# Raw Bass attention and feed-forward kernel: order of the VectorE work at the end of each pair, where the second layer norm meets the pipelined feed-forward

A Trainium2 kernel in raw Bass, reviewed for correctness before it was run.

## The reference

~~~python
import numpy as np
import jax
import jax.numpy as jnp
def _softmax(x, axis=-1):
    return jax.nn.softmax(x, axis=axis)
def _gelu(x):
    return jax.nn.gelu(x, approximate=True)
def _silu(x):
    return jax.nn.silu(x)
def _sigmoid(x):
    return jax.nn.sigmoid(x)
def _layernorm(x, axis=-1, eps=1e-05):
    m = jnp.mean(x, axis=axis, keepdims=True)
    v = jnp.var(x, axis=axis, keepdims=True)
    return (x - m) / jnp.sqrt(v + eps)
def _scatter_add(tgt, idx, src, axis=0):
    return tgt.at[idx].add(src)
def _segment_sum(src, seg, n):
    return jax.ops.segment_sum(src, seg, n)
kernel_name = 'mk_xattn_ffn_d1_seqx_r4_418a57'
def setup_inputs(seed: int=0):
    np.random.seed(seed)
    _w = jnp.asarray
    def _rec_inputs():
        import jax
        import jax.numpy as jnp
        _rk = jax.random.key(seed)
        x = -0.0003929 + 0.9999 * jax.random.normal(jax.random.fold_in(_rk, 1), (16, 256, 512), jnp.float32)
        _lenS = 256 - jax.random.randint(jax.random.fold_in(_rk, 7), (16,), 0, max(1, 256 // 4) + 1, jnp.int32)
        _lenS2 = 256 - jax.random.randint(jax.random.fold_in(_rk, 8), (16,), 0, max(1, 256 // 4) + 1, jnp.int32)
        _ctx_2048P = jax.random.normal(jax.random.fold_in(_rk, 11), (16, 16, 512), jnp.float32)
        _ctx_2048c = jax.random.dirichlet(jax.random.fold_in(_rk, 511), 0.3 * jnp.ones((16,), jnp.float32), (16, 256))
        _ctx_2048t = jnp.einsum('bsk,bkd->bsd', _ctx_2048c, _ctx_2048P)
        _ctx_2048t = _ctx_2048t * jax.lax.rsqrt(jnp.mean(jnp.square(_ctx_2048t)) + 1e-12) * 0.953939
        ctx_2048 = 2.81802e-05 + 1.00001 * (_ctx_2048t + 0.3 * jax.random.normal(jax.random.fold_in(_rk, 611), (16, 256, 512), jnp.float32))
        return (x, ctx_2048)
    x, ctx_2048 = _rec_inputs()
    def _L0_xattn_setup():
        import jax, jax.numpy as jnp
        import numpy as np
        HIDDEN = 512
        NUM_HEADS = 16
        HEAD_DIM = HIDDEN // NUM_HEADS
        CHUNK = 256
        SCALE = HEAD_DIM ** (-0.5)
        def _chunked_causal_attention(q, k, v):
            B, H, S, D = q.shape
            n_chunks = S // CHUNK
            kc = k.reshape(B, H, n_chunks, CHUNK, D).transpose(2, 0, 1, 3, 4)
            vc = v.reshape(B, H, n_chunks, CHUNK, D).transpose(2, 0, 1, 3, 4)
            j0s = jnp.arange(n_chunks) * CHUNK
            q_idx = jnp.arange(S)[:, None]
            k_off = jnp.arange(CHUNK)[None, :]
            out0 = jnp.zeros_like(q)
            m0 = jnp.full((B, H, S, 1), -jnp.inf, dtype=q.dtype)
            s0 = jnp.zeros((B, H, S, 1), dtype=q.dtype)
            def step(carry, inputs):
                out, m, s = carry
                kj, vj, j0 = inputs
                scores = jnp.einsum('bhqd,bhkd->bhqk', q, kj) * SCALE
                causal = j0 + k_off > q_idx
                scores = jnp.where(causal[None, None], -jnp.inf, scores)
                chunk_max = scores.max(axis=-1, keepdims=True)
                new_m = jnp.maximum(m, chunk_max)
                exp_old = jnp.exp(m - new_m)
                exp_c = jnp.exp(scores - new_m)
                new_s = s * exp_old + exp_c.sum(axis=-1, keepdims=True)
                out = out * (s / new_s) * exp_old + jnp.einsum('bhqk,bhkd->bhqd', exp_c / new_s, vj)
                return ((out, new_m, new_s), None)
            (out, _, _), _ = jax.lax.scan(step, (out0, m0, s0), (kc, vc, j0s))
            return out
        key = jax.random.key(seed)
        kq, kk, kv = jax.random.split(key, 3)
        B, S = (2, 1024)
        return {'query': jax.random.normal(kq, (B, S, HIDDEN), dtype=jnp.float32), 'key': jax.random.normal(kk, (B, S, HIDDEN), dtype=jnp.float32), 'value': jax.random.normal(kv, (B, S, HIDDEN), dtype=jnp.float32)}
    _L0_xattn_all = _L0_xattn_setup()
    _L0_xattn_in = {k: v for k, v in _L0_xattn_all.items() if k in ()}
    del _L0_xattn_all
    def _L0_ffn_setup():
        import jax, jax.numpy as jnp
        import numpy as np
        DIM_IN = 512
        DIM_HIDDEN = 2048
        key = jax.random.key(seed)
        k_x, k_g, k_u, k_d = jax.random.split(key, 4)
        s_in = 1.0 / np.sqrt(DIM_IN)
        s_hid = 1.0 / np.sqrt(DIM_HIDDEN)
        x = jax.random.normal(k_x, (4, 512, DIM_IN), dtype=jnp.float32)
        w_gate = jax.random.uniform(k_g, (DIM_HIDDEN, DIM_IN), jnp.float32, -s_in, s_in)
        w_up = jax.random.uniform(k_u, (DIM_HIDDEN, DIM_IN), jnp.float32, -s_in, s_in)
        w_down = jax.random.uniform(k_d, (DIM_IN, DIM_HIDDEN), jnp.float32, -s_hid, s_hid)
        return {'x': x, 'w_gate': w_gate, 'w_up': w_up, 'w_down': w_down}
    _L0_ffn_all = _L0_ffn_setup()
    _L0_ffn_in = {k: v for k, v in _L0_ffn_all.items() if k in ('w_gate', 'w_up', 'w_down')}
    del _L0_ffn_all
    return {'x': x, 'ctx_2048': ctx_2048, 'L0_ffn_w_gate': _L0_ffn_in['w_gate'], 'L0_ffn_w_up': _L0_ffn_in['w_up'], 'L0_ffn_w_down': _L0_ffn_in['w_down']}
def reference(x, ctx_2048, L0_ffn_w_gate, L0_ffn_w_up, L0_ffn_w_down):
    import jax
    import jax.numpy as jnp
    def _L0_xattn_ref(query, key, value):
        import jax, jax.numpy as jnp
        import numpy as np
        HIDDEN = 512
        NUM_HEADS = 16
        HEAD_DIM = HIDDEN // NUM_HEADS
        CHUNK = 256
        SCALE = HEAD_DIM ** (-0.5)
        def _chunked_causal_attention(q, k, v):
            B, H, S, D = q.shape
            n_chunks = S // CHUNK
            kc = k.reshape(B, H, n_chunks, CHUNK, D).transpose(2, 0, 1, 3, 4)
            vc = v.reshape(B, H, n_chunks, CHUNK, D).transpose(2, 0, 1, 3, 4)
            j0s = jnp.arange(n_chunks) * CHUNK
            q_idx = jnp.arange(S)[:, None]
            k_off = jnp.arange(CHUNK)[None, :]
            out0 = jnp.zeros_like(q)
            m0 = jnp.full((B, H, S, 1), -jnp.inf, dtype=q.dtype)
            s0 = jnp.zeros((B, H, S, 1), dtype=q.dtype)
            def step(carry, inputs):
                out, m, s = carry
                kj, vj, j0 = inputs
                scores = jnp.einsum('bhqd,bhkd->bhqk', q, kj) * SCALE
                causal = j0 + k_off > q_idx
                scores = jnp.where(causal[None, None], -jnp.inf, scores)
                chunk_max = scores.max(axis=-1, keepdims=True)
                new_m = jnp.maximum(m, chunk_max)
                exp_old = jnp.exp(m - new_m)
                exp_c = jnp.exp(scores - new_m)
                new_s = s * exp_old + exp_c.sum(axis=-1, keepdims=True)
                out = out * (s / new_s) * exp_old + jnp.einsum('bhqk,bhkd->bhqd', exp_c / new_s, vj)
                return ((out, new_m, new_s), None)
            (out, _, _), _ = jax.lax.scan(step, (out0, m0, s0), (kc, vc, j0s))
            return out
        B, S, _ = query.shape
        q = query.reshape(B, S, NUM_HEADS, HEAD_DIM).transpose(0, 2, 1, 3)
        k = key.reshape(B, S, NUM_HEADS, HEAD_DIM).transpose(0, 2, 1, 3)
        v = value.reshape(B, S, NUM_HEADS, HEAD_DIM).transpose(0, 2, 1, 3)
        out = _chunked_causal_attention(q, k, v)
        return out.transpose(0, 2, 1, 3).reshape(B, S, HIDDEN)
    def _L0_ffn_ref(x, w_gate, w_up, w_down):
        import jax, jax.numpy as jnp
        import numpy as np
        DIM_IN = 512
        DIM_HIDDEN = 2048
        gate = jnp.einsum('bsd,hd->bsh', x, w_gate)
        up = jnp.einsum('bsd,hd->bsh', x, w_up)
        gated = jax.nn.silu(gate) * up
        return jnp.einsum('bsh,dh->bsd', gated, w_down)
    x = x + _L0_xattn_ref(_layernorm(x, axis=-1), ctx_2048, ctx_2048)
    x = x + _L0_ffn_ref(_layernorm(x, axis=-1), L0_ffn_w_gate, L0_ffn_w_up, L0_ffn_w_down)
    return x
_drawn_inputs = setup_inputs
def setup_inputs(seed=0):
    import zlib
    import numpy as np
    out = dict(_drawn_inputs(seed))
    spreads = {}
    factors = {}
    for name, (base, spread) in spreads.items():
        noise = np.random.default_rng([zlib.crc32(name.encode()), seed]).standard_normal(out[name].shape)
        drawn = base * np.exp(spread * noise) if base else spread * noise
        out[name] = jnp.asarray(drawn.astype(out[name].dtype))
    for name, factor in factors.items():
        out[name] = (out[name] * factor).astype(out[name].dtype)
    return out
~~~

## The kernel before

This version deadlocked:

~~~text
DeadlockException: Deadlock detected!
simulate(): machine quiescent with 19 timeline(s) still parked — deadlock:
  core 0 I-3023: parked on DeviceAcquire { device: Engine { engine: PE, component: WAIT_STAGE }, role: OTHER, parts: DeviceParts { mask: 65535, mode: 0 } }
  core 0 I-3023: parked on SemWait { wait: SyncWait { sync_type: semaphore, id: 129, ant_name: Some("y_normed"), wait_mode: sem_ge_reg, wait_value: None, wait_reg: Some("PE_tmp_1792") }, receive_overhead_ns: 29 }
  core 0 I-3024: parked on DeviceAcquire { device: Engine { engine: PE, component: WAIT_STAGE }, role: OTHER, parts: DeviceParts { mask: 65535, mode: 0 } }
  core 0 I-3025: parked on DeviceAcquire { device: Engine { engine: PE, component: WAIT_STAGE }, role: OTHER, parts: DeviceParts { mask: 65535, mode: 0 } }
  core 0 I-3026: parked on DeviceAcquire { device: Engine { engine: PE, component: WAIT_STAGE }, role: OTHER, parts: DeviceParts { mask: 65535, mode: 0 } }
  core 0 I-3027: parked on DeviceAcquire { device: Engine { engine: PE, component: WAIT_STAGE }, role: OTHER, parts: DeviceParts { mask: 65535, mode: 0 } }
  core 0 I-3028: parked on DeviceAcquire { device: Engine { engine: PE, component: WAIT_STAGE }, role: OTHER, parts: DeviceParts { mask: 65535, mode: 0 } }
  core 0 I-3030: parked on DeviceAcquire { device: Engine { engine: PE, component: WAIT_STAGE }, role: OTHER, parts: DeviceParts { mask: 65535, mode: 0 } }
[cut]
~~~

~~~python
from contextlib import ExitStack
import concourse.bass as bass
from concourse import mybir
F32 = mybir.dt.float32
F32R = mybir.dt.float32r
BF16 = mybir.dt.bfloat16
F16 = mybir.dt.float16
ALU = mybir.AluOpType
ACT = mybir.ActivationFunctionType
AX = mybir.AxisListType
P = 128
HEADS, HD = 16, 32
EPS = 1e-5
SCALE = HD ** -0.5
NEG = -3.0e38
P_SCALE = 2.0 ** 15
VP = HD + 1
T_PAIR = 4
H_PAIR = 2 * HEADS
FILLS = H_PAIR // 4
LAG_T, LAG_V = 1, 2
MM_TICK = 16
PARTS = ((0, 6), (6, 11), (11, 16))
STACK_INC = 16 * 12
USES = FILLS + T_PAIR
INPUT_NORM = {9: 1, 25: 2}
VALUES = {2: (0, 1), 12: (1, 0), 18: (1, 1), 28: (2, 0)}
Y_STATS = {(21, 2): 0, (33, 2): 1}
Y_NORM = {(33, 1): 0, (34, 1): 1, (34, 2): 2, (35, 1): 3}
Y_TURNED = {(34, 0): 0, (34, 1): 1, (35, 1): 2, (35, 2): 3}
Y_LO = {(34, 2): 0, (35, 0): 1, (35, 1): 2, (35, 2): 3}
def feed_forward_order(h_tiles, groups, kd):
    order = []
    per = h_tiles // groups
    for g in range(groups + 1):
        for i in range(per if g < groups else 0):
            j = g * per + i
            order += [("gate", j, 0, c) for c in range(3 * kd)]
            if i == 0 and g > 0:
                order += [("down", g - 1, t, c) for t in range(T_PAIR) for c in range(3 * per)]
            order += [("up", j, 0, c) for c in range(3 * kd)]
    order += [("down", groups - 1, t, c) for t in range(T_PAIR) for c in range(3 * per)]
    return order
def build(nc, x, ctx, gu_w, dn_w, out):
    batches, seq, dim = x.shape
    h_tiles = gu_w.shape[0]
    kd = dim // P
    groups = dn_w.shape[0]
    per = h_tiles // groups
    pairs = batches // 2
    assert seq == 2 * P and dim == HEADS * HD == 4 * P and batches % 2 == 0 and per == 2
    order = feed_forward_order(h_tiles, groups, kd)
    ticks = len(order) // MM_TICK
    assert ticks * MM_TICK == len(order) and ticks >= H_PAIR + LAG_V
    ends = {}
    for n, (kind, a, b, c) in enumerate(order):
        if c == (3 * kd if kind != "down" else 3 * per) - 1:
            part = next(i for i, (lo, hi) in enumerate(PARTS) if lo <= n % MM_TICK < hi)
            ends.setdefault((n // MM_TICK, part), []).append((kind, a, b))
    x_pair = x.rearrange("(i b) (t p) d -> i p (b t) d", b=2, p=P)
    out_pair = out.rearrange("(i b) (t p) d -> i p (b t) d", b=2, p=P)
    x_batch = x.rearrange("b (t p) d -> b p t d", p=P)
    ctx_batch = ctx.rearrange("b (t p) d -> b p t d", p=P)
    with ExitStack() as stack:
        def sb(name, shape, dt=F32):
            return stack.enter_context(nc.sbuf_tensor(name, shape, dt))
        def ps(name, shape=(P, 512), dt=F32):
            return stack.enter_context(nc.psum_tensor(name, list(shape), dt))
        def sem(name):
            return stack.enter_context(nc.semaphore(name))
        gu_hi = sb("gu_hi", [P, h_tiles, 2, kd, P], F32R)
        dn_hi = sb("dn_hi", [P, h_tiles, dim], F32R)
        gu_raw = sb("gu_raw", [P, 2, kd, P])
        dn_raw = sb("dn_raw", [P, per, dim])
        gu_lo = sb("gu_lo", [P, 2, 2, kd, P], F32R)
        dn_lo = sb("dn_lo", [P, per, dim], F32R)
        yt_hi = sb("yt_hi", [P, kd, T_PAIR * P], F32R)
        yt_lo = sb("yt_lo", [P, kd, T_PAIR * P], F32R)
        h_hi = sb("h_hi", [P, per, T_PAIR * P], F32R)
        h_lo = sb("h_lo", [P, per, T_PAIR * P], F32R)
        h_full = sb("h_full", [P, 2, T_PAIR * P])
        x_ffn = sb("x_ffn", [P, T_PAIR, dim])
        x_att = sb("x_att", [P, T_PAIR, dim])
        x_in = sb("x_in", [P, 2, dim])
        ctx_in = sb("ctx_in", [P, 2, dim])
        split = sb("split", [P, 4, 2 * P], F32R)
        stacks = sb("stacks", [P, 2, 4, 2, 2 * P], F32R)
        v_parts = sb("v_parts", [P, 2, HEADS, 3, VP], BF16)
        v_rest = sb("v_rest", [P, 2, HEADS // 2, HD])
        probs = sb("probs", [P, 2, 3 * P])
        pt_hi = sb("pt_hi", [P, 2, 3 * P], F16)
        pt_lo = sb("pt_lo", [P, 2, 3 * P], F16)
        heads_out = sb("heads_out", [P, 2, 4, VP])
        quotient = sb("quotient", [P, 2, 4])
        y_in = sb("y_in", [P, dim])
        neg_max = sb("neg_max", [P, 2, 2])
        in_stats, y_stats = sb("in_stats", [P, 2, 6]), sb("y_stats", [P, 2, 6])
        in_moments, y_moments = sb("in_moments", [P, 2, 2]), sb("y_moments", [P, T_PAIR, 2])
        in_var, y_var = sb("in_var", [P, 2]), sb("y_var", [P, T_PAIR])
        in_rstd, y_rstd = sb("in_rstd", [P, 2]), sb("y_rstd", [P, T_PAIR])
        minus_half = sb("minus_half", [P, 2])
        mask = sb("mask", [P, 2 * P])
        ident = sb("ident", [P, P])
        gate_ps, up_ps = ps("gate_ps"), ps("up_ps")
        down_ps = [ps("down_ps0"), ps("down_ps1")]
        score_ps, pt_ps, pv_ps, turn_ps = ps("score_ps"), ps("pt_ps"), ps("pv_ps"), ps("turn_ps")
        x_in_loaded, ctx_loaded, x_att_loaded = sem("x_in_loaded"), sem("ctx_loaded"), sem("x_att_loaded")
        x_ffn_loaded, out_stored = sem("x_ffn_loaded"), sem("out_stored")
        gu_loaded, dn_loaded = sem("gu_loaded"), sem("dn_loaded")
        stack_loaded = [sem("stack_loaded0"), sem("stack_loaded1")]
        scores_done, pt_done, pv_done, turned = sem("scores_done"), sem("pt_done"), sem("pv_done"), sem("turned")
        gate_done, up_done, down_done = sem("gate_done"), sem("up_done"), sem("down_done")
        masked, pt_lo_done, pv_reduced = sem("masked"), sem("pt_lo_done"), sem("pv_reduced")
        quotient_done, heads_scaled, x_att_added = sem("quotient_done"), sem("heads_scaled"), sem("x_att_added")
        in_stats_done, in_moments_done, in_var_done, in_normed = (
            sem("in_stats_done"), sem("in_moments_done"), sem("in_var_done"), sem("in_normed"))
        y_stats_done, y_moments_done, y_var_done, y_normed = (
            sem("y_stats_done"), sem("y_moments_done"), sem("y_var_done"), sem("y_normed"))
        turn_lo_done = sem("turn_lo_done")
        gate_free, up_free, down_free = sem("gate_free"), sem("up_free"), sem("down_free")
        exp_done, pt_hi_done, turn_hi_done = sem("exp_done"), sem("pt_hi_done"), sem("turn_hi_done")
        tanh_done, h_hi_done = sem("tanh_done"), sem("h_hi_done")
        v1_done, v2_done, gu_hi_done, dn_hi_done = sem("v1_done"), sem("v2_done"), sem("gu_hi_done"), sem("dn_hi_done")
        zeroed, consts_ready = sem("zeroed"), sem("consts_ready")
        in_rstd_done, y_rstd_done = sem("in_rstd_done"), sem("y_rstd_done")
        v_rest_done, v_ready = sem("v_rest_done"), sem("v_ready")
        h_lo_done, gu_lo_done, dn_lo_done = sem("h_lo_done"), sem("gu_lo_done"), sem("dn_lo_done")
        sp_passed, dve_passed = sem("sp_passed"), sem("dve_passed")
        block = stack.enter_context(nc.Block())
        def starts(i, k=0):
            return isinstance(i, int) and i == 0 and k == 0
        def row(array, i):
            if isinstance(i, int):
                return array[i]
            names = "abcd"[:len(array.shape) - 1]
            return array[bass.ds(i, 1)].rearrange(f"z {' '.join(names)} -> (z a) {' '.join(names[1:])}")
        def fill_at(t, more):
            return t // 4 + 1 if t % 4 == 0 and t < (H_PAIR if more else H_PAIR - 4) else None
        def fill_use(i, g):
            return USES * i + g
        def y_use(i, tile, more):
            return USES * i + (FILLS + 1 if more else FILLS) + tile
        def gates_ended(t, part):
            before = (t, part - 1) if part else (t - 1, 2)
            return [a for kind, a, _ in ends.get(before, []) if kind == "gate"]
        @block.sync
        def _(sp):
            def load_batch(i, b):
                n = 2 * i + b
                if not starts(i, b):
                    sp.wait_ge(turned, USES * i + 4 * b)
                    sp.sem_inc(sp_passed, 1)
                    sp.wait_ge(v_ready, 2 * n)
                    sp.sem_inc(sp_passed, 1)
                sp.dma_start(x_in[:], row(x_batch, n)).then_inc(x_in_loaded, 16)
                sp.dma_start(ctx_in[:], row(ctx_batch, n)).then_inc(ctx_loaded, 16)
            def fill_stack(i, g):
                sp.wait_ge(turn_lo_done, fill_use(i, g) + 1)
                sp.sem_inc(sp_passed, 1)
                if not (isinstance(i, int) and FILLS * i + g < 2):
                    sp.wait_ge(scores_done, H_PAIR * i + 4 * (g - 1))
                for r, parts in enumerate((slice(0, 3, 2), slice(0, 4, 3), slice(1, 3, 1))):
                    for j in range(4):
                        sp.dma_start(stacks[HD * r:HD * r + HD, g % 2, j, :, :].bitcast(F32),
                                     split[HD * j:HD * j + HD, parts, :].bitcast(F32)).then_inc(stack_loaded[g % 2], 16)
            def load_gu(j):
                sp.dma_start(gu_raw[:], gu_w[j]).then_inc(gu_loaded, 16)
            def load_dn(k):
                sp.dma_start(dn_raw[:], dn_w[k]).then_inc(dn_loaded, 16)
            def hand_over(i):
                sp.wait_ge(y_normed, T_PAIR * i)
                sp.dma_start(x_ffn[:], x_att[:]).then_inc(x_ffn_loaded, 16)
            def load_pair(i):
                if not starts(i):
                    sp.wait_ge(x_ffn_loaded, 16 * i)
                    sp.sem_inc(sp_passed, 1)
                sp.dma_start(x_att[:], row(x_pair, i)).then_inc(x_att_loaded, 16)
            def attention(i, t, more):
                if fill_at(t, more) is not None:
                    fill_stack(i, fill_at(t, more))
                if t == 8:
                    load_batch(i, 1)
                if t == 24 and more:
                    load_batch(i, 2)
            def feed_forward(i, t, last):
                for part in range(3):
                    for kind, a, b in ends.get((t, part), []):
                        if kind == "up" and not (last and a + 3 >= h_tiles):
                            sp.wait_ge(gu_lo_done, h_tiles * (i - 1) + a + 3)
                            load_gu((a + 3) % h_tiles)
                        if kind == "down" and b == T_PAIR - 1 and not (last and a + 2 >= groups):
                            sp.wait_ge(dn_lo_done, groups * (i - 1) + a + 2)
                            load_dn((a + 2) % groups)
            def store(i):
                for tile in range(T_PAIR):
                    sp.wait_ge(down_free, 2 + groups * T_PAIR * i - T_PAIR + tile + 1)
                    sp.sem_inc(sp_passed, 1)
                    sp.dma_start(row(out_pair, i - 1)[:, tile, :], x_ffn[:, tile, :]).then_inc(out_stored, 16)
                sp.wait_ge(out_stored, 16 * T_PAIR * i)
                sp.sem_inc(sp_passed, 1)
            load_batch(0, 0)
            load_gu(0)
            load_dn(0)
            load_pair(0)
            fill_stack(0, 0)
            for t in range(ticks):
                attention(0, t, True)
                if t + 1 < h_tiles + 3:
                    if t + 1 <= h_tiles:
                        sp.wait_ge(gu_hi_done, t + 1)
                    else:
                        sp.wait_ge(gu_lo_done, t + 1 - h_tiles)
                    load_gu((t + 1) % h_tiles)
                if t % 2 == 1 and t // 2 + 1 < groups + 2:
                    if t // 2 + 1 <= groups:
                        sp.wait_ge(dn_hi_done, t // 2 + 1)
                    else:
                        sp.wait_ge(dn_lo_done, t // 2 + 1 - groups)
                    load_dn((t // 2 + 1) % groups)
            def pair(i, more):
                hand_over(i)
                load_pair(i)
                for t in range(ticks):
                    attention(i, t, more)
                    feed_forward(i, t, False)
                store(i)
            with sp.Fori(1, pairs - 1) as i:
                pair(i, True)
            pair(pairs - 1, False)
            hand_over(pairs)
            for t in range(ticks):
                feed_forward(pairs, t, True)
            store(pairs)
        @block.tensor
        def _(pe):
            def turn_qk(i, g):
                if g % 4 == 0:
                    pe.wait_ge(in_normed, 2 * (2 * i + g // 4) + 2)
                    pe.wait_ge(ctx_loaded, 16 * (2 * i + g // 4) + 16)
                if not starts(i, g):
                    pe.wait_ge(turn_lo_done, fill_use(i, g))
                c = (g % 4) * P
                for n, source in enumerate((x_in, ctx_in)):
                    for tile in range(2):
                        mm = pe.transpose(turn_ps[:, (2 * n + tile) * P:(2 * n + tile + 1) * P],
                                          source[:, tile, c:c + P], ident[:])
                mm.then_inc(turned, 1)
            def scores(i, t):
                if t % 4 == 0:
                    pe.wait_ge(stack_loaded[t // 4 % 2], STACK_INC * (FILLS // 2 * i + t // 8 + 1))
                if not starts(i, t):
                    pe.wait_ge(masked, 2 * (H_PAIR * i + t))
                s = stacks[0:3 * HD, t // 4 % 2, t % 4]
                for tile in range(2):
                    mm = pe.matmul(score_ps[:, tile * 2 * P:(tile + 1) * 2 * P],
                                   s[:, 0, tile * P:(tile + 1) * P], s[:, 1, :], start=True, stop=True)
                mm.then_inc(scores_done, 1)
            def turn_probs(i, t):
                pe.wait_ge(exp_done, 2 * (H_PAIR * i + t) + 2)
                if not starts(i, t):
                    pe.wait_ge(pt_lo_done, H_PAIR * i + t)
                for n in range(3):
                    mm = pe.transpose(pt_ps[:, n * P:(n + 1) * P], probs[:, t % 2, n * P:(n + 1) * P], ident[:])
                mm.then_inc(pt_done, 1)
            def values(i, t):
                if t % 8 == 0:
                    pe.wait_ge(v_ready, 4 * i + t // 8 + 1)
                pe.wait_ge(pt_lo_done, H_PAIR * i + t + 1)
                if not starts(i, t):
                    pe.wait_ge(pv_reduced, H_PAIR * i + t)
                for tile, blocks in enumerate((((0, 0),), ((1, 0), (2, 1)))):
                    for n, (b, keys) in enumerate(blocks):
                        for part in (pt_hi, pt_lo):
                            mm = pe.matmul(pv_ps[:, tile * 3 * VP:(tile + 1) * 3 * VP],
                                           part[:, t % 2, b * P:(b + 1) * P],
                                           v_parts[:, keys, t % HEADS].rearrange("p a v -> p (a v)"),
                                           start=(n == 0 and part is pt_hi),
                                           stop=(n == len(blocks) - 1 and part is pt_lo))
                mm.then_inc(pv_done, 1)
            def turn_y(i, tile, more):
                pe.wait_ge(y_normed, T_PAIR * i + tile + 1)
                if tile != 1:
                    pe.wait_ge(turn_lo_done, y_use(i, tile, more) - (1 if tile else 0))
                for k in range(kd):
                    mm = pe.transpose((turn_ps, score_ps)[tile % 2][:, k * P:(k + 1) * P],
                                      y_in[:, k * P:(k + 1) * P], ident[:])
                mm.then_inc(turned, 1)
            def product(i, n):
                kind, a, b, c = order[n]
                if kind == "down":
                    hh, term = divmod(c, 3)
                    if c == 0:
                        pe.wait_ge(down_free, groups * T_PAIR * (i - 1) + a * T_PAIR + b + 1)
                    if b == 0 and c == 0:
                        pe.wait_ge(dn_lo_done, groups * (i - 1) + a + 1)
                    if b == 0 and term == 0:
                        pe.wait_ge(h_lo_done, 2 + h_tiles * (i - 1) + per * a + hh + 1)
                    mm = pe.matmul(down_ps[b % 2][:], (h_lo if term == 1 else h_hi)[:, hh, b * P:(b + 1) * P],
                                   dn_lo[:, hh] if term == 2 else dn_hi[:, per * a + hh],
                                   start=(c == 0), stop=(c == 3 * per - 1))
                    if c == 3 * per - 1:
                        mm.then_inc(down_done, 1)
                    return
                u = 0 if kind == "gate" else 1
                k, term = divmod(c, 3)
                if c == 0:
                    pe.wait_ge((gate_free, up_free)[u], h_tiles * (i - 1) + a + 1)
                if c == 0 and u == 0:
                    pe.wait_ge(gu_lo_done, h_tiles * (i - 1) + a + 1)
                mm = pe.matmul((gate_ps, up_ps)[u][:],
                               gu_lo[:, a % 2, u, k] if term == 2 else gu_hi[:, a, u, k],
                               (yt_lo if term == 1 else yt_hi)[:, k, :], start=(c == 0), stop=(c == 3 * kd - 1))
                if c == 3 * kd - 1:
                    mm.then_inc((gate_done, up_done)[u], 1)
            def pair(i, attend=True, feed=True, more=True):
                if feed:
                    pe.wait_ge(turn_lo_done, USES * i + 1 if more else USES * i)
                for t in range(ticks):
                    for part, (lo, hi) in enumerate(PARTS):
                        if attend and part == 0 and t < H_PAIR:
                            scores(i, t)
                        if attend and part == 0 and fill_at(t, more) is not None:
                            turn_qk(i, fill_at(t, more))
                        if attend and part == 1 and 0 <= t - LAG_T < H_PAIR:
                            turn_probs(i, t - LAG_T)
                        if attend and part == 2 and 0 <= t - LAG_V < H_PAIR:
                            values(i, t - LAG_V)
                        if attend and (t, part) in Y_TURNED:
                            turn_y(i, Y_TURNED[t, part], more)
                        if feed:
                            for n in range(MM_TICK * t + lo, MM_TICK * t + hi):
                                product(i, n)
            pe.wait_ge(consts_ready, 3)
            turn_qk(0, 0)
            pair(0, feed=False)
            pe.wait_ge(gu_hi_done, h_tiles)
            pe.wait_ge(dn_hi_done, groups)
            with pe.Fori(1, pairs - 1) as i:
                pair(i)
            pair(pairs - 1, more=False)
            pair(pairs, attend=False, more=False)
        @block.vector
        def _(dve):
            def input_norm(i, b):
                n = 2 * i + b
                dve.wait_ge(x_in_loaded, 16 * n + 16)
                for tile in range(2):
                    dve.bn_stats(in_stats[:, tile, :], x_in[:, tile, :]).then_inc(in_stats_done, 1)
                dve.wait_ge(in_stats_done, 2 * n + 2)
                dve.sem_inc(dve_passed, 1)
                for tile in range(2):
                    dve.bn_aggr(in_moments[:, tile, :], in_stats[:, tile, :]).then_inc(in_moments_done, 1)
                dve.wait_ge(in_moments_done, 2 * n + 2)
                dve.tensor_scalar(in_var[:], in_moments[:, :, 1], EPS, None, ALU.add).then_inc(in_var_done, 1)
                dve.wait_ge(in_rstd_done, n + 1)
                for tile in range(2):
                    dve.tensor_scalar(x_in[:, tile, :], x_in[:, tile, :], in_moments[:, tile, 0:1],
                                      in_rstd[:, tile:tile + 1], ALU.subtract, ALU.mult).then_inc(in_normed, 1)
            def y_stats_of(i, half):
                dve.wait_ge(x_att_added, FILLS * i + 4 * half + 4)
                for tile in range(2):
                    dve.bn_stats(y_stats[:, tile, :], x_att[:, 2 * half + tile, :]).then_inc(y_stats_done, 1)
                dve.wait_ge(y_stats_done, 4 * i + 2 * half + 2)
                dve.sem_inc(dve_passed, 1)
                for tile in range(2):
                    dve.bn_aggr(y_moments[:, 2 * half + tile, :], y_stats[:, tile, :]).then_inc(y_moments_done, 1)
                dve.wait_ge(y_moments_done, 4 * i + 2 * half + 2)
                dve.tensor_scalar(y_var[:, 2 * half:2 * half + 2], y_moments[:, 2 * half:2 * half + 2, 1], EPS, None, ALU.add).then_inc(y_var_done, 1)
            def y_norm(i, tile, more):
                if tile % 2 == 0:
                    dve.wait_ge(y_rstd_done, 2 * i + tile // 2 + 1)
                if tile:
                    dve.wait_ge(turned, y_use(i, tile, more))
                dve.tensor_scalar(y_in[:], x_att[:, tile, :], y_moments[:, tile, 0:1],
                                  y_rstd[:, tile:tile + 1], ALU.subtract, ALU.mult).then_inc(y_normed, 1)
            def mask_scores(i, t):
                dve.wait_ge(scores_done, H_PAIR * i + t + 1)
                if not (isinstance(i, int) and H_PAIR * i + t < 2):
                    dve.wait_ge(pt_done, H_PAIR * i + t - 1)
                dve.sem_inc(dve_passed, 1)
                for tile, (lo, hi, m) in enumerate(((0, P, P), (P, 3 * P, 0))):
                    dve.tensor_tensor_reduce(probs[:, t % 2, lo:hi], score_ps[:, tile * 2 * P:tile * 2 * P + hi - lo],
                                             mask[:, m:], -SCALE, -NEG, ALU.add, ALU.min,
                                             neg_max[:, t % 2, tile:tile + 1]).then_inc(masked, 1)
            def split_qk_lo(i, g):
                use = fill_use(i, g)
                dve.wait_ge(turn_hi_done, use + 1)
                dve.tensor_tensor(split[:, 1:4:2, :], turn_ps[:].rearrange("p (a n) -> p a n", a=2),
                                  split[:, 0:4:2, :].bitcast(F32), ALU.subtract).then_inc(turn_lo_done, 1)
            def split_y_lo(i, tile, more):
                dve.wait_ge(turn_hi_done, y_use(i, tile, more) + 1)
                cols = slice(tile * P, (tile + 1) * P)
                dve.tensor_tensor(yt_lo[:, :, cols], (turn_ps, score_ps)[tile % 2][:].rearrange("p (k n) -> p k n", k=kd),
                                  yt_hi[:, :, cols].bitcast(F32), ALU.subtract).then_inc(turn_lo_done, 1)
            def split_probs_lo(i, t):
                dve.wait_ge(pt_hi_done, H_PAIR * i + t + 1)
                dve.scalar_tensor_tensor(out=pt_lo[:, t % 2, :], in0=pt_ps[:, 0:3 * P], scalar=P_SCALE,
                                         in1=pt_hi[:, t % 2, :], op0=ALU.mult, op1=ALU.subtract
                                         ).then_inc(pt_lo_done, 1)
            def collect_head(i, t):
                dve.wait_ge(pv_done, H_PAIR * i + t + 1)
                if t % 4 == 0 and not starts(i, t):
                    dve.wait_ge(x_att_added, FILLS * i + t // 4)
                dve.tensor_reduce(heads_out[:, :, t % 4, :],
                                  pv_ps[:, 0:6 * VP].rearrange("p (q a v) -> p q v a", q=2, a=3),
                                  AX.X, ALU.add).then_inc(pv_reduced, 1)
                if t % 4 < 3:
                    return
                g = t // 4
                dve.wait_ge(pv_reduced, H_PAIR * i + t + 1)
                dve.reciprocal(quotient[:], heads_out[:, :, :, HD]).then_inc(quotient_done, 1)
                dve.wait_ge(quotient_done, FILLS * i + g + 1)
                dve.tensor_tensor(heads_out[:, :, :, 0:HD], heads_out[:, :, :, 0:HD],
                                  quotient[:].unsqueeze(3).broadcast_to([P, 2, 4, HD]), ALU.mult
                                  ).then_inc(heads_scaled, 1)
                if g == 0:
                    dve.wait_ge(x_att_loaded, 16 * i + 16)
                dve.wait_ge(heads_scaled, FILLS * i + g + 1)
                xs = x_att[:, 2 * (g // 4):2 * (g // 4) + 2, (g % 4) * P:(g % 4 + 1) * P].rearrange(
                    "p q (h d) -> p q h d", h=4)
                dve.tensor_tensor(xs, xs, heads_out[:, :, :, 0:HD], ALU.add).then_inc(x_att_added, 1)
            def gated(i, j):
                n = h_tiles * (i - 1) + j
                dve.wait_ge(tanh_done, n + 1)
                hf = h_full[:, j % 2, :]
                dve.scalar_tensor_tensor(out=hf, in0=hf, scalar=1.0, in1=gate_ps[:], op0=ALU.add, op1=ALU.mult
                                         ).then_inc(gate_free, 1)
            def hidden(i, j):
                n = h_tiles * (i - 1) + j
                dve.wait_ge(up_done, n + 1)
                dve.wait_ge(gate_free, n + 2)
                hf = h_full[:, j % 2, :]
                dve.scalar_tensor_tensor(out=hf, in0=hf, scalar=0.5, in1=up_ps[:], op0=ALU.mult, op1=ALU.mult
                                         ).then_inc(up_free, 1)
            def add_down(i, k, tile):
                n = groups * T_PAIR * (i - 1) + T_PAIR * k + tile
                dve.wait_ge(down_done, n + 1)
                if k == 0 and tile == 0:
                    dve.wait_ge(x_ffn_loaded, 16 * i)
                if k:
                    dve.wait_ge(down_free, 2 + n - T_PAIR + 1)
                dve.tensor_tensor(x_ffn[:, tile, :], x_ffn[:, tile, :], down_ps[tile % 2][:], ALU.add
                                  ).then_inc(down_free, 1)
            def pair(i, attend=True, feed=True, more=True):
                for t in range(ticks):
                    for part in range(3):
                        if attend and part == 0 and t < H_PAIR:
                            mask_scores(i, t)
                        if attend and part == 1 and fill_at(t, more) is not None:
                            split_qk_lo(i, fill_at(t, more))
                        if attend and part == 1 and 0 <= t - LAG_T < H_PAIR:
                            split_probs_lo(i, t - LAG_T)
                        if attend and part == 2 and 0 <= t - LAG_V < H_PAIR:
                            collect_head(i, t - LAG_V)
                        if attend and part == 2 and t in INPUT_NORM and (more or INPUT_NORM[t] == 1):
                            input_norm(i, INPUT_NORM[t])
                        if attend and (t, part) in Y_STATS:
                            y_stats_of(i, Y_STATS[t, part])
                        if feed:
                            for j in gates_ended(t, part):
                                gated(i, j)
                            for kind, a, b in ends.get((t, part), []):
                                if kind == "up":
                                    hidden(i, a)
                                if kind == "down":
                                    add_down(i, a, b)
                        if attend and (t, part) in Y_LO:
                            split_y_lo(i, Y_LO[t, part], more)
                        if attend and (t, part) in Y_NORM:
                            y_norm(i, Y_NORM[t, part], more)
            dve.sem_inc(gate_free, 1)
            dve.sem_inc(up_free, 1)
            dve.sem_inc(down_free, 2)
            dve.wait_ge(consts_ready, 3)
            input_norm(0, 0)
            split_qk_lo(0, 0)
            pair(0, feed=False)
            with dve.Fori(1, pairs - 1) as i:
                pair(i)
            pair(pairs - 1, more=False)
            pair(pairs, attend=False, more=False)
        @block.scalar
        def _(act):
            def exponentials(i, t):
                for tile, (lo, hi) in enumerate(((0, P), (P, 3 * P))):
                    act.wait_ge(masked, 2 * (H_PAIR * i + t) + tile + 1)
                    p = probs[:, t % 2, lo:hi]
                    act.activation(p, p, ACT.Exp, bias=neg_max[:, t % 2, tile:tile + 1], scale=-1.0
                                   ).then_inc(exp_done, 1)
            def split_qk_hi(i, g):
                act.wait_ge(turned, fill_use(i, g) + 1)
                if not starts(i, g):
                    act.wait_ge(stack_loaded[(g - 1) % 2], STACK_INC * (FILLS // 2 * i + (g - 1) // 2 + 1))
                act.activation(split[:, 0:4:2, :], turn_ps[:].rearrange("p (a n) -> p a n", a=2), ACT.Copy
                               ).then_inc(turn_hi_done, 1)
            def split_y_hi(i, tile, more):
                act.wait_ge(turned, y_use(i, tile, more) + 1)
                if tile == 0 and not starts(i):
                    act.wait_ge(up_done, h_tiles * i)
                act.activation(yt_hi[:, :, tile * P:(tile + 1) * P],
                               (turn_ps, score_ps)[tile % 2][:].rearrange("p (k n) -> p k n", k=kd), ACT.Copy
                               ).then_inc(turn_hi_done, 1)
            def split_probs_hi(i, t):
                act.wait_ge(pt_done, H_PAIR * i + t + 1)
                if not (isinstance(i, int) and H_PAIR * i + t < 2):
                    act.wait_ge(pv_done, H_PAIR * i + t - 1)
                act.activation(pt_hi[:, t % 2, :], pt_ps[:, 0:3 * P], ACT.Copy, scale=P_SCALE
                               ).then_inc(pt_hi_done, 1)
            def values_first(i, b, half):
                n = 2 * i + b
                act.wait_ge(ctx_loaded, 16 * n + 16)
                if not starts(i, b):
                    act.wait_ge(pv_done, HEADS * n - HEADS // 2 + 8 * half)
                h = slice(8 * half, 8 * half + 8)
                act.activation(v_parts[:, :, h, 0, 0:HD],
                               ctx_in[:].rearrange("p t (h d) -> p t h d", h=HEADS)[:, :, h, :], ACT.Copy
                               ).then_inc(v1_done, 1)
            def values_second(i, b, half):
                act.wait_ge(v_rest_done, 2 * (2 * i + b) + half + 1)
                act.activation(v_parts[:, :, 8 * half:8 * half + 8, 1, 0:HD], v_rest[:], ACT.Copy
                               ).then_inc(v2_done, 1)
            def tanh(i, j):
                n = h_tiles * (i - 1) + j
                act.wait_ge(gate_done, n + 1)
                act.wait_ge(h_lo_done, n + 1)
                act.activation(h_full[:, j % 2, :], gate_ps[:], ACT.Tanh, scale=0.5).then_inc(tanh_done, 1)
            def split_h_hi(i, j):
                act.wait_ge(up_free, h_tiles * (i - 1) + j + 2)
                act.activation(h_hi[:, j % per, :], h_full[:, j % 2, :], ACT.Copy).then_inc(h_hi_done, 1)
            def weights_hi(t):
                if t < h_tiles:
                    act.wait_ge(gu_loaded, 16 * t + 16)
                    act.activation(gu_hi[:, t], gu_raw[:], ACT.Copy).then_inc(gu_hi_done, 1)
                if t % 2 == 0 and t // 2 < groups:
                    act.wait_ge(dn_loaded, 16 * (t // 2) + 16)
                    act.activation(dn_hi[:, t // 2 * per:(t // 2 + 1) * per], dn_raw[:], ACT.Copy
                                   ).then_inc(dn_hi_done, 1)
            def pair(i, attend=True, feed=True, more=True, load=False):
                for t in range(ticks):
                    for part in range(3):
                        if attend and part == 0 and t < H_PAIR:
                            exponentials(i, t)
                        if attend and part == 0 and fill_at(t, more) is not None:
                            split_qk_hi(i, fill_at(t, more))
                        if attend and part == 1 and 0 <= t - LAG_T < H_PAIR:
                            split_probs_hi(i, t - LAG_T)
                        if attend and part == 1 and t in VALUES and (more or VALUES[t][0] < 2):
                            values_first(i, *VALUES[t])
                        if attend and part == 2 and t in VALUES and (more or VALUES[t][0] < 2):
                            values_second(i, *VALUES[t])
                        if feed:
                            for kind, a, b in ends.get((t, part), []):
                                if kind == "gate":
                                    tanh(i, a)
                                if kind == "up":
                                    split_h_hi(i, a)
                        if attend and (t, part) in Y_LO:
                            split_y_hi(i, Y_LO[t, part], more)
                        if load and part == 2:
                            weights_hi(t)
            act.wait_ge(consts_ready, 3)
            values_first(0, 0, 0)
            split_qk_hi(0, 0)
            values_second(0, 0, 0)
            pair(0, feed=False, load=True)
            with act.Fori(1, pairs - 1) as i:
                pair(i)
            pair(pairs - 1, more=False)
            pair(pairs, attend=False, more=False)
        @block.gpsimd
        def _(pool):
            def input_rstd(i, b):
                pool.wait_ge(in_var_done, 2 * i + b + 1)
                pool.tensor_tensor(in_rstd[:], in_var[:], minus_half[:], ALU.pow).then_inc(in_rstd_done, 1)
            def y_rstd_of(i, half):
                pool.wait_ge(y_var_done, 2 * i + half + 1)
                pool.tensor_tensor(y_rstd[:, 2 * half:2 * half + 2], y_var[:, 2 * half:2 * half + 2], minus_half[:], ALU.pow).then_inc(y_rstd_done, 1)
            def values_rest(i, b, half):
                h = slice(8 * half, 8 * half + 8)
                pool.wait_ge(v1_done, 2 * (2 * i + b) + half + 1)
                if not starts(i, 2 * b + half):
                    pool.wait_ge(v_ready, 2 * (2 * i + b) + half)
                pool.tensor_tensor(v_rest[:], ctx_in[:].rearrange("p t (h d) -> p t h d", h=HEADS)[:, :, h, :],
                                   v_parts[:, :, h, 0, 0:HD], ALU.subtract).then_inc(v_rest_done, 1)
            def values_third(i, b, half):
                pool.wait_ge(v2_done, 2 * (2 * i + b) + half + 1)
                h = slice(8 * half, 8 * half + 8)
                pool.tensor_tensor(v_parts[:, :, h, 2, 0:HD], v_rest[:], v_parts[:, :, h, 1, 0:HD],
                                   ALU.subtract).then_inc(v_ready, 1)
            def split_h_lo(i, j):
                pool.wait_ge(h_hi_done, h_tiles * (i - 1) + j + 1)
                pool.tensor_tensor(h_lo[:, j % per, :], h_full[:, j % 2, :], h_hi[:, j % per, :].bitcast(F32),
                                   ALU.subtract).then_inc(h_lo_done, 1)
            def weights_gu_lo(n, j):
                pool.wait_ge(gu_loaded, 16 * (h_tiles + n + 1))
                pool.tensor_tensor(gu_lo[:, j % 2].rearrange("p u k n -> p (u k n)"),
                                   gu_raw[:].rearrange("p u k n -> p (u k n)"),
                                   gu_hi[:, j].bitcast(F32).rearrange("p u k n -> p (u k n)"), ALU.subtract
                                   ).then_inc(gu_lo_done, 1)
            def weights_dn_lo(n, k):
                pool.wait_ge(dn_loaded, 16 * (groups + n + 1))
                pool.tensor_tensor(dn_lo[:], dn_raw[:], dn_hi[:, per * k:per * (k + 1)].bitcast(F32), ALU.subtract
                                   ).then_inc(dn_lo_done, 1)
            def pair(i, attend=True, feed=True, more=True, load=False):
                for t in range(ticks):
                    for part in range(3):
                        if attend and part == 1 and t in VALUES and (more or VALUES[t][0] < 2):
                            values_rest(i, *VALUES[t])
                        if attend and part == 2 and t in VALUES and (more or VALUES[t][0] < 2):
                            values_third(i, *VALUES[t])
                        if attend and part == 2 and t in INPUT_NORM and (more or INPUT_NORM[t] == 1):
                            input_rstd(i, INPUT_NORM[t])
                        if attend and (t, part) in Y_STATS:
                            y_rstd_of(i, Y_STATS[t, part])
                        if feed:
                            for kind, a, b in ends.get((t, part), []):
                                if kind == "up":
                                    split_h_lo(i, a)
                                    if i is not pairs or a + 2 < h_tiles:
                                        pool.wait_ge(up_done, h_tiles * (i - 1) + a + 1)
                                        weights_gu_lo(h_tiles * (i - 1) + a + 2, (a + 2) % h_tiles)
                                if kind == "down" and b == T_PAIR - 1 and (i is not pairs or a + 1 < groups):
                                    pool.wait_ge(down_done, T_PAIR * (groups * (i - 1) + a + 1))
                                    weights_dn_lo(groups * (i - 1) + a + 1, (a + 1) % groups)
                        if load and part == 2 and h_tiles <= t < h_tiles + 2:
                            pool.wait_ge(gu_hi_done, t - h_tiles + 1)
                            weights_gu_lo(t - h_tiles, t - h_tiles)
                        if load and part == 2 and t == h_tiles + 2:
                            pool.wait_ge(dn_hi_done, 1)
                            weights_dn_lo(0, 0)
            pool.sem_inc(h_lo_done, 2)
            pool.memset(minus_half[:], -0.5)
            pool.memset(ident[:], 0.0).then_inc(zeroed, 1)
            pool.memset(mask[:], 0.0).then_inc(zeroed, 1)
            pool.memset(v_parts[:].rearrange("p t h a v -> p (t h a v)"), 0.0).then_inc(zeroed, 1)
            pool.wait_ge(zeroed, 3)
            pool.affine_select(out=ident[:], in_=ident[:], compare_op=ALU.not_equal, fill=1.0, base=0,
                               pattern=[[-1, P]], channel_multiplier=1).then_inc(consts_ready, 1)
            pool.affine_select(out=mask[:, P:], in_=mask[:, P:], compare_op=ALU.is_ge, fill=NEG, base=0,
                               pattern=[[-1, P]], channel_multiplier=1).then_inc(consts_ready, 1)
            pool.memset(v_parts[:, :, :, 0, HD], 1.0).then_inc(consts_ready, 1)
            values_rest(0, 0, 0)
            input_rstd(0, 0)
            values_third(0, 0, 0)
            pair(0, feed=False, load=True)
            with pool.Fori(1, pairs - 1) as i:
                pair(i)
            pair(pairs - 1, more=False)
            pair(pairs, attend=False, more=False)
def kernel(x, ctx_2048, L0_ffn_w_gate, L0_ffn_w_up, L0_ffn_w_down):
    import numpy as np
    import concourse.bacc as bacc
    from concourse.bass_utils import run_bass_kernel_spmd
    x, ctx = np.ascontiguousarray(x), np.ascontiguousarray(ctx_2048)
    hidden, dim = L0_ffn_w_gate.shape
    h_tiles, kd = hidden // P, dim // P
    gu = np.stack([np.asarray(w).reshape(h_tiles, P, kd, P) for w in (L0_ffn_w_gate, L0_ffn_w_up)])
    gu = np.ascontiguousarray(gu.transpose(1, 4, 0, 3, 2))
    dn = np.ascontiguousarray(np.asarray(L0_ffn_w_down).reshape(dim, h_tiles // 2, 2, P).transpose(1, 3, 2, 0))
    nc = bacc.Bacc("TRN2", target_bir_lowering=False, num_devices=1)
    arrays = {"x_dram": x, "ctx_dram": ctx, "gu_dram": gu, "dn_dram": dn}
    args = [nc.dram_tensor(n, a.shape, mybir.dt.from_np(a.dtype), kind="ExternalInput").ap()
            for n, a in arrays.items()]
    out = nc.dram_tensor("out_dram", x.shape, F32, kind="ExternalOutput").ap()
    build(nc, *args, out)
    r = run_bass_kernel_spmd(nc, [arrays], core_ids=[0])
    return r.results[0]["out_dram"]
~~~

## The change

The kernel overlaps attention for one pair of batches with the feed-forward of the previous pair, on a schedule of 36 ticks with three parts each. The previous version stopped with TensorE waiting on `y_normed`, because VectorE reached `y_norm` only after feed-forward work that needs later matmuls. This version issues `y_norm` ahead of `gated`, `hidden` and `add_down` in the same part, so that `turn_y` receives its operand before the products of that part.

~~~diff
--- before.py
+++ after.py
@@ -455,8 +455,10 @@
                         if attend and part == 2 and t in INPUT_NORM and (more or INPUT_NORM[t] == 1):
                             input_norm(i, INPUT_NORM[t])
                         if attend and (t, part) in Y_STATS:
                             y_stats_of(i, Y_STATS[t, part])
+                        if attend and (t, part) in Y_NORM:
+                            y_norm(i, Y_NORM[t, part], more)
                         if feed:
                             for j in gates_ended(t, part):
                                 gated(i, j)
                             for kind, a, b in ends.get((t, part), []):
@@ -465,10 +467,8 @@
                                 if kind == "down":
                                     add_down(i, a, b)
                         if attend and (t, part) in Y_LO:
                             split_y_lo(i, Y_LO[t, part], more)
-                        if attend and (t, part) in Y_NORM:
-                            y_norm(i, Y_NORM[t, part], more)
             dve.sem_inc(gate_free, 1)
             dve.sem_inc(up_free, 1)
             dve.sem_inc(down_free, 2)
             dve.wait_ge(consts_ready, 3)
~~~

## The check

The check is the build for the chip, then a run in the instruction-level simulator with its race detector on. The run must end, and the outputs must be finite and agree with the reference within bounds. The ways it can end:

A. it passes
B. a data race: two accesses to the same memory (SBUF, PSUM or DRAM) that nothing orders, a PSUM bank conflict among them
C. a semaphore race: a wait that different increments can meet, or an increment or clear that is not ordered with a wait and can change what the wait sees
D. deadlock or hang: instructions wait on each other for ever, whether the build finds the cycle, the simulator stops, or the run times out
E. NaN or inf turns up in an output or on the way
F. wrong values: finite, but they differ from the reference by more than the check allows
G. a read of memory that was never written or still holds another tile's data, or an access out of bounds
H. the build refuses the kernel: no space, an operand or instruction that the hardware rules do not allow, or a check of the builder such as low-precision accumulation
I. the chip stops the program with an error

## The review, before the run

**The cycle that was there.** With `h_tiles`=16 and `groups`=8, `order` has 576 products, which is 36 ticks. `up` 15 ends at product 551, in (34,1). TensorE runs `turn_y(1)` before products 550–554, and it needs `y_normed` ≥ 4i+2. VectorE used to run `hidden(15)`, which waits for `up_done` = 16i, before `y_norm(1)`. Now `y_norm(1)` comes first and needs only `turned` ≥ `y_use(i,1)`, which `turn_y(0)` in (34,0) supplies. That cycle is gone.

**The rest of the tail.**
- (34,2): `y_norm(2)` needs `turn_y(1)` and `y_rstd_done` ≥ 2i+2. Both come earlier.
- (35,1): `turn_y(2)` needs `turn_lo_done` ≥ `y_use(i,1)`, given by `split_y_lo(0)` in (34,2). `y_norm(3)` then needs `turn_y(2)`, which precedes that part's products.
- (35,2): `turn_y(3)` needs the low split of tile 1, done in (35,0).
- Down tiles end in (34,2), (35,0), (35,1) and (35,2). Each `down_free` wait of TensorE asks for the add two tiles back. No cycle found.

**Buffers touched by the move.** `y_in` is rewritten only after `turned` covers the previous tile. Across pairs, VectorE has already passed `split_y_lo(3)`, which follows that transpose. `yt_hi` is guarded by `act.wait_ge(up_done, h_tiles * i)`. `x_att` is reloaded only after `y_normed` ≥ 4i and the copy into `x_ffn`.

**Other counts.**
- `gu_lo_done` ends at 2+112+14 = 128, and `gate` 15 of the last pass needs 128.
- `dn_lo_done` ends at 1+56+7 = 64, and 64 is needed.
- The gate/up loads number 144 = 16+128, and the down loads 72 = 8+64.
- `stack_loaded[0]` reaches 192·29 for the last attention pair.
- Each semaphore has one producing engine or ordered DMA groups.

**Least trusted place: TensorE entering pair 7.** The entry wait is `pe.wait_ge(turn_lo_done, USES * i + 1 if more else USES * i)`. One initial fill plus twelve uses per full pair gives 12·7+1 = 85 after pair 6. The loop trips wait for 12i+1, which is the full count. `pair(pairs - 1, more=False)` waits for 84, although pair 6 was a full pair. The shorter count is right only for `pair(pairs, ...)`, where the total is 85+7+4 = 96.

Use 85 is `split_y_lo(6, 3)`. Tile 3 is odd, so it sits in `score_ps`. The first thing TensorE does in pair 7 is `scores(7, 0)`, which writes `score_ps`. Its own waits do not cover the gap:
- `stack_loaded[0]` ≥ 192·29 was filled around tick 28 of pair 6.
- `masked` ≥ 448 was reached at tick 31.

`turn_qk(7, 1)` does wait for 85, but it is issued after `scores`. It therefore protects `turn_ps` and the `yt_lo` reads, not `score_ps`. Each engine runs its own `Fori`, and no barrier appears at loop exit.

The timing is bad too. VectorE in (35,2) runs `add_down(7, 3)` first, which waits for product 575, and only then `split_y_lo(3)`. TensorE goes from product 575 straight to `scores(7, 0)`. The write is therefore unordered with VectorE's read, and formally with ScalarE's `split_y_hi(6, 3)`, and likely lands before VectorE's read. The Trainium skill's PSUM page says that TensorE writing a bank while another engine reads the same bank and quadrant is a collision that the hardware does not arbitrate. Without a detector, `yt_lo` for tile 3 would hold scores minus `yt_hi`, and the outputs would be wrong.

Trips 1 to 6 are ordered there, so the run should reach pair 7 before anything is reported.

**Numerics and build.** The mask, the shifted exponent, the high/low splits and the tanh form of SiLU agree with the reference. The change reorders existing instructions, and the previous version already built.

Chances: A 8%, B 78%, C 2%, D 5%, E 1%, F 4%, G 1%, H 0.5%, I 0.5%.

Forecast: B

## The result

The version failed with a data race.

~~~text
PsumBankConflict: PSUM bank conflict (core 0): PE WRITE(score_ps) and the earlier Activation READ(score_ps) both use PSUM bank 4, partitions 0-31, and nothing orders them: the earlier instruction is Activation instruction #1031 and engine PE is only synchronized with Activation instructions through #1030. Two engines may not access one 2048-byte PSUM bank within the same 32-partition quadrant at the same time, reads included and whether or not their bytes overlap (here partitions 0-127 on Activation and 0-127 on PE): the bank is one single-ported RAM per partition and the hardware does not arbitrate. On trn2 the NEFF runs to completion and NRT reports TRAINIUM_NC_ERROR_TYPE_PSUM_COLLISION (NRT_EXEC_COMPLETED_WITH_ERR, code 1004), a colliding read can return corrupted data and a colliding Activation or DVE write is mostly dropped; measured for every pairing of a PE write, an Activation read or write and a DVE read or write in one block, clean across quadrants and across banks. Order the two with a semaphore wait, or put them on different banks. (neuron-cc's scheduler fences such pairs, in a pass concourse does not run; Tile serializes the accesses to each PSUM bank.)
Prior Instruction I-8148 : ACT Activation wait:S[turned]>=R[Activation_tmp_8145] out=[dt.float32r@yt_hi_set+384:[[2048, 128], [512, 4], [1, 128]]] in=[dt.float32@score_ps_set:[[512, 128], [1, 512]], 0, 1, 0] func=ActivationFunctionType.Copy  update:S[turn_hi_done]++1
Current Instruction I-3095 :  PE Matmult wait:S[masked]>=448 out=[dt.float32@score_ps_set:[[512, 128], [1, 256]]] in=[dt.float32r@stacks_set+256:[[4096, 96], [1, 256]], dt.float32r@stacks_set:[[4096, 96], [1, 128]]] start_tensor_calc=True stop_tensor_calc=True tile_size=(128, 128) tile_position=(0, 0) 
~~~

## The repair

A later version passed the same check. Against the failing version:

~~~diff
--- before.py
+++ after.py
@@ -314,7 +314,7 @@
                     mm.then_inc((gate_done, up_done)[u], 1)
             def pair(i, attend=True, feed=True, more=True):
                 if feed:
-                    pe.wait_ge(turn_lo_done, USES * i + 1 if more else USES * i)
+                    pe.wait_ge(turn_lo_done, USES * i + (1 if attend else 0))
                 for t in range(ticks):
                     for part, (lo, hi) in enumerate(PARTS):
                         if attend and part == 0 and t < H_PAIR:
@@ -338,7 +338,7 @@
             with pe.Fori(1, pairs - 1) as i:
                 pair(i)
             pair(pairs - 1, more=False)
-            pair(pairs, attend=False, more=False)
+            pair(pairs, attend=False)
         @block.vector
         def _(dve):
             def input_norm(i, b):
@@ -478,7 +478,7 @@
             with dve.Fori(1, pairs - 1) as i:
                 pair(i)
             pair(pairs - 1, more=False)
-            pair(pairs, attend=False, more=False)
+            pair(pairs, attend=False)
         @block.scalar
         def _(act):
             def exponentials(i, t):
@@ -566,7 +566,7 @@
             with act.Fori(1, pairs - 1) as i:
                 pair(i)
             pair(pairs - 1, more=False)
-            pair(pairs, attend=False, more=False)
+            pair(pairs, attend=False)
         @block.gpsimd
         def _(pool):
             def input_rstd(i, b):
@@ -646,7 +646,7 @@
             with pool.Fori(1, pairs - 1) as i:
                 pair(i)
             pair(pairs - 1, more=False)
-            pair(pairs, attend=False, more=False)
+            pair(pairs, attend=False)
 def kernel(x, ctx_2048, L0_ffn_w_gate, L0_ffn_w_up, L0_ffn_w_down):
     import numpy as np
     import concourse.bacc as bacc
~~~

## Which parts matter

Each of these was run through the same check:

- only the part of the repair at lines 317 to 317 (from `pe.wait_ge(turn_lo_done, USES * i + 1 if more else USES * i)`) of the failing version: passed the check
- only the part of the repair at lines 341 to 341 (from `pair(pairs, attend=False, more=False)`) of the failing version: failed with a data race, as before
- only the part of the repair at lines 481 to 481 (from `pair(pairs, attend=False, more=False)`) of the failing version: failed with a data race, as before
- only the part of the repair at lines 569 to 569 (from `pair(pairs, attend=False, more=False)`) of the failing version: failed with a data race, as before
- only the part of the repair at lines 649 to 649 (from `pair(pairs, attend=False, more=False)`) of the failing version: failed with a data race, as before

## Why

The fault is TensorE's entry wait in `pair`: `pe.wait_ge(turn_lo_done, USES * i + 1 if more else USES * i)`. It lets `more`, which describes the pair being entered, set a count that depends on the pairs already finished.

`turn_lo_done` rises once for the first fill. It then rises `USES` = 12 times per full pair, from eight fills and four y tiles. After pair 6 the total is 1 + 12·7 = 85. Loop trips i = 1 to 6 wait for 12i + 1, the full count at that point. `pair(pairs - 1, more=False)` is pair 7. It skips its own last fill, so it waits for 84, but the pair before it skipped nothing. Increment 84 is `split_y_lo(6, 2)`. Increment 85 is `split_y_lo(6, 3)`.

Tile 3 is odd, so `(turn_ps, score_ps)[tile % 2]` puts it in `score_ps`. The readers of that tile are `split_y_hi(6, 3)` on ScalarE and `split_y_lo(6, 3)` on VectorE. With a wait of 84, TensorE may go on to `scores(7, 0)`, which overwrites all 512 columns of `score_ps`. Its own waits do not help. `stack_loaded[0]` ≥ 192·29 comes from the fill at tick 28 of pair 6, and `masked` ≥ 448 comes from `mask_scores(6, 31)`. `turn_qk(7, 1)` does wait for 85, but `pair` issues it after `scores`.

The tool message matches. The current instruction carries `S[masked]>=448`, which is 2·(32·7 + 0), so it is `scores(7, 0)`. The prior one writes `yt_hi_set+384`, the first column of tile 3, and reads `score_ps`. TensorE is synchronized with ScalarE through #1030 and not #1031. That fits: in ScalarE's code `split_y_hi(6, 2)` directly precedes `split_y_hi(6, 3)`, and increment 84 covers only the former.

The line was already in the version that deadlocked. Moving `y_norm` did not create the race. It let the run reach pair 7.

In the repair, the changed wait at line 317, `USES * i + (1 if attend else 0)`, is the cure. Run alone, it passed. Pair 7 now waits for 85, and `split_y_lo(6, 3)` itself waits for `turn_hi_done` ≥ 85, so both reads of `score_ps` precede the write. This is a real ordering and does not merely silence the check. Pair 8, with `attend=False`, still waits for 96, which is exact: 85 plus pair 7's seven fills and four tiles.

The other four edits drop `more=False` from the last `pair` call on TensorE, VectorE, ScalarE and GpSimd. Each alone failed as before. On VectorE, ScalarE and GpSimd every use of `more` in that call is behind `attend`, so they change nothing. On TensorE the old wait also read `more`. Line 341 alone would therefore make pair 8 wait for 97 when only 96 increments exist, which would never be met. The race in pair 7 came first, so that hang was not run. Once line 317 is repaired, line 341 has no effect.

The tool stopped at the ScalarE read. By the code, the VectorE read is equally unordered, but the message printed above does not name that pair. That #1030 is `split_y_hi(6, 2)` is read from the code, not stated by the tool.

## On a chip

It would probably do harm on a chip. The Trainium skill's PSUM page says two engines on one bank and quadrant at the same time are not arbitrated, that the run ends with status 1004, and that colliding reads return wrong data. By the code, VectorE's `split_y_lo(6, 3)` follows `add_down(6, 7, 3)`, which waits for the last product, while TensorE goes straight from that product to `scores(7, 0)`, so `yt_lo` for tile 3 would probably be built from scores (not run).

## The review in hindsight

The forecast was right, and so was the place. The deciding step was counting `turn_lo_done` over the pairs: "waits for 84, although pair 6 was a full pair". The review then tied the missing increment 85 to tile 3, and tile 3 to `score_ps` by parity.

It also closed the easy way out by noting that `turn_qk(7, 1)` waits for 85 only after `scores` is issued. It checked the two waits of `scores(7, 0)` with numbers, including the `masked` ≥ 448 that the tool printed. It named both unordered readers, ScalarE's among them, which is the one the tool reported.

It kept the fault apart from the moved lines: it showed that the old cycle was gone, noted that trips 1 to 6 are ordered, and so expected pair 7 to be reached.

## What to carry to other kernels

When a loop's last trips are peeled with a flag, check whether each wait counts work of the pair being entered or of the pairs already finished; a flag about the former must not shorten a count of the latter below the total that the finished pairs reach. Work the totals out for every peeled call and not only for the loop body, because here only the first call after the loop was one increment short. When a deadlock is removed, review the code the run never reached before. For a PSUM bank shared by two purposes, find the wait that precedes the first write of the new use, since a correct wait issued just after it does not order that write.
